# Conditional MLP kernel: last-batch normalisation tail shared between engines, new last-layer order, later release of the x staging slots, re-spaced weight splits

A Trainium2 kernel in raw Bass, reviewed for correctness before it was run.

## The reference

~~~python
import numpy as np
import jax
import jax.numpy as jnp
def _softmax(x, axis=-1):
    return jax.nn.softmax(x, axis=axis)
def _gelu(x):
    return jax.nn.gelu(x, approximate=True)
def _silu(x):
    return jax.nn.silu(x)
def _sigmoid(x):
    return jax.nn.sigmoid(x)
def _layernorm(x, axis=-1, eps=1e-05):
    m = jnp.mean(x, axis=axis, keepdims=True)
    v = jnp.var(x, axis=axis, keepdims=True)
    return (x - m) / jnp.sqrt(v + eps)
def _scatter_add(tgt, idx, src, axis=0):
    return tgt.at[idx].add(src)
def _segment_sum(src, seg, n):
    return jax.ops.segment_sum(src, seg, n)
kernel_name = 'mk_cond_seq_d1_seqx_r2_a484a7'
def setup_inputs(seed: int=0):
    np.random.seed(seed)
    _w = jnp.asarray
    def _rec_inputs():
        import jax
        import jax.numpy as jnp
        _rk = jax.random.key(seed)
        x = -7.109e-05 + 0.9999 * jax.random.normal(jax.random.fold_in(_rk, 1), (16, 512, 512), jnp.float32)
        _lenS = 512 - jax.random.randint(jax.random.fold_in(_rk, 7), (16,), 0, max(1, 512 // 4) + 1, jnp.int32)
        _lenS2 = 512 - jax.random.randint(jax.random.fold_in(_rk, 8), (16,), 0, max(1, 512 // 4) + 1, jnp.int32)
        itok_B_0_2 = jax.random.randint(jax.random.fold_in(_rk, 11), (16,), 0, 3, jnp.int32)
        return (x, itok_B_0_2)
    x, itok_B_0_2 = _rec_inputs()
    def _L0_cond_setup():
        import jax, jax.numpy as jnp
        import numpy as np
        H = 512
        EPS = 1e-05
        def _gelu(x):
            return jax.nn.gelu(x, approximate=False)
        key = jax.random.key(seed)
        ks = jax.random.split(key, 16)
        s = 1.0 / np.sqrt(H)
        inp = {'x': jax.random.normal(ks[0], (64, 512, H), dtype=jnp.float32), 'condition': jax.random.randint(ks[1], (64,), 0, 3), 'w1_nr': jax.random.normal(ks[2], (H, H), dtype=jnp.float32) * s, 'b1_nr': jnp.zeros((H,), dtype=jnp.float32), 'w2_nr': jax.random.normal(ks[3], (H, H), dtype=jnp.float32) * s, 'b2_nr': jnp.zeros((H,), dtype=jnp.float32), 'w1_tsr': jax.random.normal(ks[4], (H, H), dtype=jnp.float32) * s, 'b1_tsr': jnp.zeros((H,), dtype=jnp.float32), 'w2_tsr': jax.random.normal(ks[5], (H, H), dtype=jnp.float32) * s, 'b2_tsr': jnp.zeros((H,), dtype=jnp.float32), 'w1_sr': jax.random.normal(ks[6], (H, 2 * H), dtype=jnp.float32) * s, 'b1_sr': jnp.zeros((2 * H,), dtype=jnp.float32), 'w2_sr': jax.random.normal(ks[7], (2 * H, H), dtype=jnp.float32) * (1.0 / np.sqrt(2 * H)), 'b2_sr': jnp.zeros((H,), dtype=jnp.float32), 'w3_sr': jax.random.normal(ks[8], (H, H), dtype=jnp.float32) * s, 'b3_sr': jnp.zeros((H,), dtype=jnp.float32), 'gamma': jnp.ones((H,), dtype=jnp.float32), 'beta': jnp.zeros((H,), dtype=jnp.float32)}
        return inp
    _L0_cond_all = _L0_cond_setup()
    _L0_cond_in = {k: v for k, v in _L0_cond_all.items() if k in ('w1_nr', 'b1_nr', 'w2_nr', 'b2_nr', 'w1_tsr', 'b1_tsr', 'w2_tsr', 'b2_tsr', 'w1_sr', 'b1_sr', 'w2_sr', 'b2_sr', 'w3_sr', 'b3_sr', 'gamma', 'beta')}
    del _L0_cond_all
    return {'x': x, 'itok_B_0_2': itok_B_0_2, 'L0_cond_w1_nr': _L0_cond_in['w1_nr'], 'L0_cond_b1_nr': _L0_cond_in['b1_nr'], 'L0_cond_w2_nr': _L0_cond_in['w2_nr'], 'L0_cond_b2_nr': _L0_cond_in['b2_nr'], 'L0_cond_w1_tsr': _L0_cond_in['w1_tsr'], 'L0_cond_b1_tsr': _L0_cond_in['b1_tsr'], 'L0_cond_w2_tsr': _L0_cond_in['w2_tsr'], 'L0_cond_b2_tsr': _L0_cond_in['b2_tsr'], 'L0_cond_w1_sr': _L0_cond_in['w1_sr'], 'L0_cond_b1_sr': _L0_cond_in['b1_sr'], 'L0_cond_w2_sr': _L0_cond_in['w2_sr'], 'L0_cond_b2_sr': _L0_cond_in['b2_sr'], 'L0_cond_w3_sr': _L0_cond_in['w3_sr'], 'L0_cond_b3_sr': _L0_cond_in['b3_sr'], 'L0_cond_gamma': _L0_cond_in['gamma'], 'L0_cond_beta': _L0_cond_in['beta']}
def reference(x, itok_B_0_2, L0_cond_w1_nr, L0_cond_b1_nr, L0_cond_w2_nr, L0_cond_b2_nr, L0_cond_w1_tsr, L0_cond_b1_tsr, L0_cond_w2_tsr, L0_cond_b2_tsr, L0_cond_w1_sr, L0_cond_b1_sr, L0_cond_w2_sr, L0_cond_b2_sr, L0_cond_w3_sr, L0_cond_b3_sr, L0_cond_gamma, L0_cond_beta):
    import jax
    import jax.numpy as jnp
    def _L0_cond_ref(x, condition, w1_nr, b1_nr, w2_nr, b2_nr, w1_tsr, b1_tsr, w2_tsr, b2_tsr, w1_sr, b1_sr, w2_sr, b2_sr, w3_sr, b3_sr, gamma, beta):
        import jax, jax.numpy as jnp
        import numpy as np
        H = 512
        EPS = 1e-05
        def _gelu(x):
            return jax.nn.gelu(x, approximate=False)
        out_nr = _gelu(jnp.einsum('bth,hk->btk', x, w1_nr) + b1_nr)
        out_nr = jnp.einsum('bth,hk->btk', out_nr, w2_nr) + b2_nr
        out_tsr = _gelu(jnp.einsum('bth,hk->btk', x, w1_tsr) + b1_tsr)
        out_tsr = jnp.einsum('bth,hk->btk', out_tsr, w2_tsr) + b2_tsr
        h = _gelu(jnp.einsum('bth,hk->btk', x, w1_sr) + b1_sr)
        h = _gelu(jnp.einsum('bth,hk->btk', h, w2_sr) + b2_sr)
        out_sr = jnp.einsum('bth,hk->btk', h, w3_sr) + b3_sr
        c = condition[:, None, None]
        out = jnp.where(c == 0, out_nr, jnp.where(c == 1, out_tsr, jnp.where(c == 2, out_sr, jnp.zeros_like(x))))
        y = x + out
        mu = jnp.mean(y, axis=-1, keepdims=True)
        var = jnp.mean((y - mu) ** 2, axis=-1, keepdims=True)
        return (y - mu) * jax.lax.rsqrt(var + EPS) * gamma + beta
    x = _L0_cond_ref(x, itok_B_0_2, L0_cond_w1_nr, L0_cond_b1_nr, L0_cond_w2_nr, L0_cond_b2_nr, L0_cond_w1_tsr, L0_cond_b1_tsr, L0_cond_w2_tsr, L0_cond_b2_tsr, L0_cond_w1_sr, L0_cond_b1_sr, L0_cond_w2_sr, L0_cond_b2_sr, L0_cond_w3_sr, L0_cond_b3_sr, L0_cond_gamma, L0_cond_beta)
    return x
_drawn_inputs = setup_inputs
def setup_inputs(seed=0):
    import zlib
    import numpy as np
    out = dict(_drawn_inputs(seed))
    spreads = {'L0_cond_b1_nr': (0.0, 0.1),
     'L0_cond_b2_nr': (0.0, 0.1),
     'L0_cond_b1_tsr': (0.0, 0.332),
     'L0_cond_b2_tsr': (0.0, 0.1),
     'L0_cond_b1_sr': (0.0, 0.319),
     'L0_cond_b2_sr': (0.0, 0.1),
     'L0_cond_b3_sr': (0.0, 0.1),
     'L0_cond_gamma': (1.0, 0.2),
     'L0_cond_beta': (0.0, 0.1)}
    factors = {}
    for name, (base, spread) in spreads.items():
        noise = np.random.default_rng([zlib.crc32(name.encode()), seed]).standard_normal(out[name].shape)
        drawn = base * np.exp(spread * noise) if base else spread * noise
        out[name] = jnp.asarray(drawn.astype(out[name].dtype))
    for name, factor in factors.items():
        out[name] = (out[name] * factor).astype(out[name].dtype)
    return out
~~~

## The kernel before

This version passed the check below.

~~~python
from contextlib import ExitStack
import concourse.bass as bass
from concourse import mybir
P = 128
NBATCH = 16
T = 512
H = 512
HC = H // P
TT = T // P
EPS = 1e-5
NR, TSR, SR, NONE = 0, 1, 2, 3
W1, W2, W3 = {NR: 0, SR: 8, TSR: 28}, {NR: 4, SR: 16, TSR: 32}, {SR: 24}
N_WCHUNK = 36
B1, B2 = {NR: 0, TSR: 4, SR: 8}, {SR: 16}
N_BCOL = 20
R_GAMMA, R_BETA, N_ROW = 3, 4, 5
PAIRS = {"nr": 0, "sr": 4, "sr3": 12, "tsr": 14}
EARLY = [("x0", 0), ("nr", 0), ("x0", 1), ("nr", 1), ("nr", 2), ("nr", 3),
         ("sr", 0), ("sr", 1), ("sr", 2), ("sr", 3)]
EARLY_SLOTS = [0, 1, 2, 3, 4, 0, 1, 2, 3, 4]
N_PROLOGUE = 6
SR2 = [("sr", n) for n in range(4, 8)]
X1 = [("x1", 0), ("x1", 1)]
BY_GPSIMD = [("sr3", 0), ("sr3", 1)] + [("tsr", n) for n in range(4)]
def late_loads(kind):
    rest = list(zip(SR2 + BY_GPSIMD, [2, 0, 1, 2] + [0, 1, 2, 0, 1, 2]))
    x1 = list(zip(X1, [0, 1]))
    return x1 + rest if kind == NR else rest + x1
def conditional_mlp(nc, x, x_t, cond, weights, bias_cols, rows, out):
    fp32, fp32r, i32 = mybir.dt.float32, mybir.dt.float32r, mybir.dt.int32
    ALU, ACT = mybir.AluOpType, mybir.ActivationFunctionType
    ctx = ExitStack()
    with ctx:
        def sb(name, shape, dt=fp32):
            return ctx.enter_context(nc.sbuf_tensor(name, shape, dt))
        def sem(name):
            return ctx.enter_context(nc.semaphore(name))
        w_hi = sb("w_hi", [P, N_WCHUNK, H], fp32r)
        w_lo = sb("w_lo", [P, N_WCHUNK, H], fp32r)
        stage = sb("stage", [P, 3, 2, T])
        x_hi = sb("x_hi", [P, HC, T], fp32r)
        x_lo = sb("x_lo", [P, HC, T], fp32r)
        g_hi = sb("g_hi", [P, 4, T], fp32r)
        g_lo = sb("g_lo", [P, 4, T], fp32r)
        y = sb("y", [P, TT, H])
        row = sb("row", [P, N_ROW, H])
        bcol = sb("bcol", [P, N_BCOL])
        cond_sb = sb("cond_sb", [1, NBATCH], i32)
        bn = sb("bn", [P, TT, 6])
        mv = sb("mv", [P, TT, 2])
        var_eps = sb("var_eps", [P, TT])
        rstd = sb("rstd", [P, TT])
        power = sb("power", [P, TT])
        bank = [ctx.enter_context(nc.psum_tensor(f"bank{i}", [P, 512], fp32)) for i in range(8)]
        g_hi32 = g_hi[:, :, :].bitcast(fp32)
        x_hi32 = x_hi[:, :, :].bitcast(fp32)
        w_hi32 = w_hi[:, :, :].bitcast(fp32)
        s_const = sem("s_const")
        s_cond = sem("s_cond")
        s_row0 = sem("s_row0")
        s_rows = sem("s_rows")
        s_power = sem("s_power")
        s_full = [sem(f"s_full{i}") for i in range(5)]
        s_loaded = {item: sem(f"s_loaded_{item[0]}_{item[1]}") for item in BY_GPSIMD}
        s_hi = sem("s_hi")
        s_split = {g: sem(f"s_split_{g}") for g in ("x0", "x1", "nr", "sr", "sr3", "tsr")}
        s_xs = sem("s_xs")
        s_stage = sem("s_stage")
        s_h = sem("s_h")
        s_g = sem("s_g")
        s_gs = sem("s_gs")
        s_y = sem("s_y")
        s_acc = sem("s_acc")
        s_row = [sem(f"s_x_row{t}") for t in range(TT)]
        s_xb = sem("s_xb")
        s_ev = sem("s_ev")
        s_bn = sem("s_bn")
        s_mv = sem("s_mv")
        s_var = sem("s_var")
        s_own = sem("s_own")
        s_rstd = sem("s_rstd")
        s_rstd_end = sem("s_rstd_end")
        s_v = sem("s_v")
        s_v_end = sem("s_v_end")
        s_n = sem("s_n")
        s_fin = sem("s_fin")
        s_out = [sem(f"s_out{t}") for t in range(TT)]
        def take(eng, s, n=1):
            eng.wait_ge(s, n)
            eng.sem_inc(s, -n)
        def dispatch(eng, c, body):
            with eng.If_cmp(c, NR, "IS_EQ"):
                body(NR)
            with eng.Else():
                with eng.If_cmp(c, SR, "IS_EQ"):
                    body(SR)
                with eng.Else():
                    with eng.If_cmp(c, TSR, "IS_EQ"):
                        body(TSR)
                    with eng.Else():
                        body(NONE)
        def over_batches(eng, step):
            eng.wait_ge(s_cond, 16)
            c = eng.alloc_register(f"condition_{eng.engine.name}")
            eng.reg_load(c, cond_sb[0:1, 0:1])
            def run(b, first, last):
                def read_next():
                    if not last:
                        eng.reg_load(c, cond_sb[0:1, bass.ds(b + 1, 1)])
                dispatch(eng, c, step(read_next, first, last))
            run(0, True, False)
            with eng.Fori(1, NBATCH - 1) as b:
                run(b, False, False)
            run(NBATCH - 1, False, True)
        def slot(s):
            return stage[:, s, :, :] if s < 3 else y[:, 2 * (s - 3):2 * (s - 3) + 2, :]
        def n_hidden(kind):
            return {NR: 4, TSR: 4, SR: 8, NONE: 0}[kind]
        def hidden_bank(kind, j):
            if kind != SR:
                return j
            return (3, 2)[j] if j < 2 else 4 + (j - 2) % 4
        def operand(item):
            group, n = item
            if group in PAIRS:
                n += PAIRS[group]
            c = slice(2 * n, 2 * n + 2)
            if group in PAIRS:
                return w_hi[:, c, :], w_lo[:, c, :], w_hi32[:, c, :]
            return x_hi[:, c, :], x_lo[:, c, :], x_hi32[:, c, :]
        def slot_of(kind):
            return {**dict(zip(EARLY, EARLY_SLOTS)), **dict(late_loads(kind))}
        block = ctx.enter_context(nc.Block())
        @block.sync
        def _(eng):
            x_rows = x.rearrange("b (p c) h -> b p c h", c=TT)
            out_rows = out.rearrange("b (p c) h -> b p c h", c=TT)
            x_halves = x_t.rearrange("b f p n -> (b f) p n")
            def load_slot(s, src, full=None):
                eng.dma_start(slot(s), src.rearrange("p (c n) -> p c n", c=2)).then_inc(full or s_full[s], 16)
            def tile_of(dram, b, t):
                return dram[bass.ds(b, 1), :, t, :].rearrange("a p h -> p (a h)")
            def store(b, t):
                take(eng, s_fin)
                eng.dma_start(tile_of(out_rows, b, t), y[:, t, :]).then_inc(s_out[t], 16)
            def load_row(b, t):
                eng.dma_start(y[:, t, :], tile_of(x_rows, b, t)).then_inc(s_row[t], 16)
            def load_item(item, s, former):
                group, n = item
                if former:
                    eng.wait_ge(s_split[former[0]], former[1] + 1)
                load_slot(s, weights[PAIRS[group] + n] if group in PAIRS else x_halves[n + (2 if group == "x1" else 0)],
                          s_loaded.get(item))
            in_slot = {}
            for i, (item, s) in enumerate(zip(EARLY, EARLY_SLOTS)):
                load_item(item, s, in_slot.get(s))
                in_slot[s] = item
                if i == 3:
                    eng.dma_start(cond_sb[:, :], cond.rearrange("(a b) -> a b", a=1)).then_inc(s_cond, 16)
                    eng.dma_start(bcol[:, :], bias_cols).then_inc(s_const, 16)
                    eng.dma_start(row[0:1, :, :], rows.rearrange("(a r) h -> a r h", a=1)).then_inc(s_row0, 16)
            def body(kind):
                held = dict(in_slot)
                for i, (item, s) in enumerate(late_loads(kind)):
                    if i == 2:
                        for t in range(TT):
                            if t % 2 == 0:
                                y_item = in_slot[3 + t // 2]
                                eng.wait_ge(s_split[y_item[0]], y_item[1] + 1)
                            load_row(0, t)
                    load_item(item, s, held[s])
                    held[s] = item
                for f in range(2):
                    eng.wait_ge(s_split[held[f][0]], held[f][1] + 1)
            eng.wait_ge(s_cond, 16)
            c = eng.alloc_register("condition_SP")
            eng.reg_load(c, cond_sb[0:1, 0:1])
            dispatch(eng, c, body)
            def step(b, last=False):
                if not last:
                    for f in range(2):
                        take(eng, s_stage)
                        load_slot(f, x_halves[bass.ds(b * 2 + (2 + f), 1), :, :].rearrange("a p n -> p (a n)"))
                def reload(t):
                    take(eng, s_out[t], 16)
                    load_row(b, t)
                for t in range(TT):
                    store(b - 1, t)
                    if t >= 2:
                        reload(t - 2)
                reload(2)
                reload(3)
            with eng.Fori(1, NBATCH - 1) as b:
                step(b)
            step(NBATCH - 1, True)
            for t in range(TT):
                store(NBATCH - 1, t)
            for t in range(TT):
                take(eng, s_out[t], 16)
        @block.tensor
        def _(eng):
            def product(dst, a_hi, a_lo, b_hi, b_lo, first, final):
                eng.matmul(dst, a_hi, b_hi, start=first, stop=False)
                eng.matmul(dst, a_hi, b_lo, start=False, stop=False)
                return eng.matmul(dst, a_lo, b_hi, start=False, stop=final)
            def layer1(kind, j, staged=False):
                dst, n = bank[hidden_bank(kind, j)][:, :], bass.ts(j % HC, P)
                wide = 2 if kind == SR else 1
                for c in range(HC):
                    if staged and c % 2 == 0:
                        eng.wait_ge(s_split["x0"], c // 2 + 1)
                        eng.wait_ge(s_split["nr"], c // 2 + 1)
                    w = W1[kind] + wide * c + j // HC
                    last = product(dst, w_hi[:, w, n], w_lo[:, w, n], x_hi[:, c, :], x_lo[:, c, :], c == 0, c == HC - 1)
                last.then_inc(s_h, 1)
            def layer2_sr(j, i):
                w, n = W2[SR] + j, bass.ts(i, P)
                return product(bank[i][:, :], w_hi[:, w, n], w_lo[:, w, n], g_hi[:, j % 4, :], g_lo[:, j % 4, :], j == 0, j == 7)
            def last_layer(w, claim, last):
                def add(j, t):
                    n = bass.ts(t, P)
                    return product(bank[4 + t][:, :], g_hi[:, j, n], g_lo[:, j, n], w_hi[:, w + j, :], w_lo[:, w + j, :], j == 0, j == HC - 1)
                order = ([(j, t) for t in range(2) for j in range(3)] + [(3, 0), (3, 1)] +
                         [(j, t) for t in range(2, 4) for j in range(4)] if last else
                         [(j, t) for j in range(2) for t in range(TT)] + [(j, t) for t in range(TT) for j in (2, 3)])
                seen = 0
                for j, t in order:
                    if j == seen:
                        take(eng, s_gs)
                        seen += 1
                    if claim and j == 0:
                        take(eng, s_acc)
                    sums = add(j, t)
                    if j == HC - 1:
                        sums.then_inc(s_y, 1)
            def step(read_next, first, last):
                def body(kind):
                    if not first:
                        for f in range(2):
                            take(eng, s_xs)
                            eng.sem_inc(s_stage, 1)
                    if kind == NONE:
                        read_next()
                        return
                    if kind == SR:
                        eng.wait_ge(s_split["sr"], 4)
                    if kind == TSR:
                        eng.wait_ge(s_split["tsr"], 4)
                    if first and kind != NR:
                        eng.wait_ge(s_split["x0"], 2)
                    if kind != SR:
                        for j in range(HC):
                            layer1(kind, j, staged=first and kind == NR and j == 0)
                            if j == 0:
                                read_next()
                        if kind == NR:
                            eng.wait_ge(s_split["nr"], 4)
                        last_layer(W2[kind], claim=True, last=last)
                        return
                    for j in range(4):
                        if j == 2:
                            take(eng, s_acc, 4)
                        layer1(kind, j)
                        if j == 0:
                            read_next()
                    for j in range(6):
                        if j % 2 == 0:
                            eng.wait_ge(s_split["sr"], 5 + j // 2)
                        if j != 1:
                            take(eng, s_gs)
                        for i in range(HC):
                            if j == 0 and i == 2:
                                take(eng, s_gs)
                            layer2_sr(j, i)
                        if j + 4 < 8:
                            layer1(kind, j + 4)
                    eng.wait_ge(s_split["sr"], 8)
                    take(eng, s_gs, 2)
                    for i in range(HC):
                        layer2_sr(6, i)
                        layer2_sr(7, i).then_inc(s_h, 1)
                    eng.wait_ge(s_split["sr3"], 2)
                    last_layer(W3[SR], claim=False, last=last)
                return body
            eng.sem_inc(s_acc, 4)
            over_batches(eng, step)
        @block.scalar
        def _(eng):
            def hi_slot(s, dst):
                take(eng, s_full[s], 16)
                eng.copy(dst, slot(s)).then_inc(s_hi, 1)
            def split_item(item, s):
                hi_slot(s, operand(item)[0])
            def gelu(psum, slot, col, landed=1):
                if landed:
                    take(eng, s_h, landed)
                b = bcol[:, col:col + 1]
                eng.activation(g_hi[:, slot, :], psum, ACT.Gelu, bias=b)
                eng.activation(psum, psum, ACT.Gelu, bias=b).then_inc(s_g, 1)
            def step(read_next, first, last):
                def body(kind):
                    def split(items):
                        for item in items if first else []:
                            split_item(item, slot_of(kind)[item])
                    read_next()
                    split(EARLY[6:7] if kind == NR else EARLY[6:] + SR2)
                    for j in range(n_hidden(kind)):
                        gelu(bank[hidden_bank(kind, j)][:, :], j % 4, B1[kind] + j)
                        if kind == NR:
                            split((EARLY[7:9], EARLY[9:10], [], [])[j])
                    split(X1)
                    if not first and not last:
                        for f in range(2):
                            hi_slot(f, x_hi[:, 2 * f:2 * f + 2, :])
                    if kind == NR:
                        split(SR2)
                    if kind == SR:
                        for i in range(HC):
                            gelu(bank[i][:, :], i, B2[SR] + i, (1, 1, 2, 0)[i])
                    for t in range(0 if last else TT):
                        take(eng, s_v)
                        take(eng, s_rstd)
                        eng.activation(y[:, t, :], y[:, t, :], ACT.Copy, scale=rstd[:, t:t + 1]).then_inc(s_n, 1)
                return body
            for item, s in zip(EARLY[:N_PROLOGUE], EARLY_SLOTS):
                split_item(item, s)
            eng.wait_ge(s_const, 16)
            over_batches(eng, step)
        @block.vector
        def _(eng):
            def lo_slot(s, lo, hi32):
                take(eng, s_hi)
                return eng.tensor_tensor(lo, slot(s), hi32, ALU.subtract)
            def split_item(item, s):
                _, lo, hi32 = operand(item)
                lo_slot(s, lo, hi32).then_inc(s_split[item[0]], 1)
            def lo_chunk(psum, slot):
                take(eng, s_g)
                eng.tensor_tensor(g_lo[:, slot, :], psum, g_hi32[:, slot, :], ALU.subtract).then_inc(s_gs, 1)
            def residual(kind, t):
                take(eng, s_xb)
                if kind != NONE:
                    take(eng, s_y)
                    eng.tensor_tensor(y[:, t, :], bank[4 + t][:, :], y[:, t, :], ALU.add).then_inc(s_ev, 1)
            def stats(kind, t):
                if kind != NONE:
                    take(eng, s_ev)
                    eng.sem_inc(s_acc, 1)
                eng.bn_stats(bn[:, t, :], y[:, t, :]).then_inc(s_bn, 1)
            def moments(kind, t):
                take(eng, s_bn)
                eng.bn_aggr(mv[:, t, :], bn[:, t, :]).then_inc(s_mv, 1)
            def centre(kind, t, done):
                take(eng, s_mv)
                eng.sem_inc(s_var, 1)
                eng.scalar_tensor_tensor(out=y[:, t, :], in0=y[:, t, :], scalar=mv[:, t, 0:1], in1=row[:, R_GAMMA, :],
                                         op0=ALU.subtract, op1=ALU.mult).then_inc(done, 1)
            def finish(t):
                take(eng, s_v_end)
                take(eng, s_rstd_end)
                eng.scalar_tensor_tensor(out=y[:, t, :], in0=y[:, t, :], scalar=rstd[:, t:t + 1], in1=row[:, R_BETA, :],
                                         op0=ALU.mult, op1=ALU.add).then_inc(s_fin, 1)
            def step(read_next, first, last):
                def body(kind):
                    def split(items):
                        for item in items if first else []:
                            split_item(item, slot_of(kind)[item])
                    read_next()
                    split(EARLY[6:7] if kind == NR else EARLY[6:] + SR2)
                    for j in range(n_hidden(kind)):
                        lo_chunk(bank[hidden_bank(kind, j)][:, :], j % 4)
                        if kind == NR:
                            split((EARLY[7:9], EARLY[9:10], [], [])[j])
                    split(X1)
                    if first:
                        eng.wait_ge(s_split["x1"], 2)
                        eng.sem_inc(s_xs, 2)
                    elif not last:
                        for f in range(2):
                            c = slice(2 * f, 2 * f + 2)
                            lo_slot(f, x_lo[:, c, :], x_hi32[:, c, :]).then_inc(s_xs, 1)
                    if kind == NR:
                        split(SR2[:2])
                    if kind == SR:
                        for i in range(HC):
                            lo_chunk(bank[i][:, :], i)
                    if first:
                        eng.wait_ge(s_rows, 1)
                    if last:
                        for t in range(TT + 1):
                            if t < TT:
                                residual(kind, t)
                            if t > 0:
                                centre(kind, t - 1, s_v_end)
                            if t < TT:
                                stats(kind, t)
                                moments(kind, t)
                            if t > 0:
                                finish(t - 1)
                        return
                    for t in range(0, TT, 2):
                        residual(kind, t)
                        residual(kind, t + 1)
                        stats(kind, t)
                        stats(kind, t + 1)
                        moments(kind, t)
                        moments(kind, t + 1)
                        centre(kind, t, s_v)
                        centre(kind, t + 1, s_v)
                        if kind == NR:
                            split(SR2[2 + t // 2:3 + t // 2])
                return body
            for item, s in zip(EARLY[:N_PROLOGUE], EARLY_SLOTS):
                split_item(item, s)
            over_batches(eng, step)
        @block.gpsimd
        def _(eng):
            eng.memset(power[:, :], -0.5).then_inc(s_power, 1)
            eng.wait_ge(s_power, 1)
            eng.wait_ge(s_row0, 16)
            eng.partition_broadcast(row[:, :, :].rearrange("p r h -> p (r h)"), row[0:1, :, :].rearrange("p r h -> p (r h)"),
                                    P).then_inc(s_rows, 1)
            eng.wait_ge(s_rows, 1)
            def step(read_next, first, last):
                def body(kind):
                    read_next()
                    def split_items():
                        for item in BY_GPSIMD:
                            hi, lo, hi32 = operand(item)
                            s = slot_of(kind)[item]
                            eng.wait_ge(s_loaded[item], 16)
                            eng.tensor_scalar(hi, slot(s), 1.0, 0.0, ALU.mult, ALU.add).then_inc(s_own, 1)
                            take(eng, s_own)
                            eng.tensor_tensor(lo, slot(s), hi32, ALU.subtract).then_inc(s_split[item[0]], 1)
                    for t in range(TT):
                        take(eng, s_row[t], 16)
                        if kind == NONE:
                            eng.sem_inc(s_xb, 1)
                        else:
                            eng.tensor_tensor(y[:, t, :], y[:, t, :], row[:, kind, :], ALU.add).then_inc(s_xb, 1)
                    if first and kind != NR:
                        split_items()
                    n = 1 if last else 2
                    for t in range(0, TT, n):
                        take(eng, s_var, n)
                        eng.tensor_scalar(var_eps[:, t:t + n], mv[:, t:t + n, 1], EPS, None, ALU.add).then_inc(s_own, 1)
                        take(eng, s_own)
                        eng.tensor_tensor(rstd[:, t:t + n], var_eps[:, t:t + n], power[:, t:t + n], ALU.pow).then_inc(
                            s_rstd_end if last else s_rstd, n)
                    for t in range(0 if last else TT):
                        take(eng, s_n)
                        eng.tensor_tensor(y[:, t, :], y[:, t, :], row[:, R_BETA, :], ALU.add).then_inc(s_fin, 1)
                    if first and kind == NR:
                        split_items()
                return body
            over_batches(eng, step)
def kernel(x, itok_B_0_2, L0_cond_w1_nr, L0_cond_b1_nr, L0_cond_w2_nr, L0_cond_b2_nr, L0_cond_w1_tsr, L0_cond_b1_tsr,
           L0_cond_w2_tsr, L0_cond_b2_tsr, L0_cond_w1_sr, L0_cond_b1_sr, L0_cond_w2_sr, L0_cond_b2_sr, L0_cond_w3_sr,
           L0_cond_b3_sr, L0_cond_gamma, L0_cond_beta):
    import numpy as np
    import concourse.bacc as bacc
    from concourse.bass_utils import run_bass_kernel_spmd
    x = np.ascontiguousarray(x)
    def by_column(w):
        h, n = w.shape
        return np.asarray(w).reshape(P, HC, n // H, H).transpose(1, 2, 0, 3).reshape(-1, P, H)
    def by_chunk(w):
        return np.asarray(w).reshape(-1, P, H)
    chunks = np.concatenate([
        by_column(L0_cond_w1_nr), by_chunk(L0_cond_w2_nr), by_column(L0_cond_w1_sr), by_chunk(L0_cond_w2_sr),
        by_chunk(L0_cond_w3_sr), by_column(L0_cond_w1_tsr), by_chunk(L0_cond_w2_tsr)])
    arrays = {
        "x": x,
        "x_t": np.ascontiguousarray(
            x.reshape(NBATCH, P, TT, P, HC).transpose(0, 4, 3, 2, 1).reshape(NBATCH, 2, 2, P, T).transpose(0, 1, 3, 2, 4)
        ).reshape(NBATCH, 2, P, 2 * T),
        "cond": np.ascontiguousarray(itok_B_0_2),
        "weights": np.ascontiguousarray(chunks.reshape(N_WCHUNK // 2, 2, P, H).transpose(0, 2, 1, 3)).reshape(-1, P, 2 * H),
        "bias_cols": np.ascontiguousarray(np.concatenate([
            np.asarray(L0_cond_b1_nr), np.asarray(L0_cond_b1_tsr), np.asarray(L0_cond_b1_sr), np.asarray(L0_cond_b2_sr)]).reshape(N_BCOL, P).T),
        "rows": np.stack([np.asarray(a) for a in (L0_cond_b2_nr, L0_cond_b2_tsr, L0_cond_b3_sr, L0_cond_gamma, L0_cond_beta)]),
    }
    nc = bacc.Bacc("TRN2", target_bir_lowering=False, num_devices=1)
    args = [nc.dram_tensor(n, a.shape, mybir.dt.from_np(a.dtype), kind="ExternalInput").ap() for n, a in arrays.items()]
    out = nc.dram_tensor("out", x.shape, mybir.dt.float32, kind="ExternalOutput").ap()
    conditional_mlp(nc, *args, out)
    result = run_bass_kernel_spmd(nc, [arrays], core_ids=[0])
    return result.results[0]["out"]
~~~

## The change

The last batch's tail is spread over three engines. VectorE only adds the residual, takes the statistics and centres; ScalarE and GpSimd scale and shift row tiles 0 to 2, and VectorE finishes tile 3 itself. The last layer of that batch starts all four accumulators on hidden chunk 0, so TensorE has work while later chunks are being prepared. TensorE also keeps its bookkeeping on `s_xs` and `s_stage` behind its first layer-1 group, and VectorE moves part of the `sr` weight splitting later in an NR first batch.

~~~diff
--- before.py
+++ after.py
@@ -219,10 +219,10 @@
             def last_layer(w, claim, last):
                 def add(j, t):
                     n = bass.ts(t, P)
                     return product(bank[4 + t][:, :], g_hi[:, j, n], g_lo[:, j, n], w_hi[:, w + j, :], w_lo[:, w + j, :], j == 0, j == HC - 1)
-                order = ([(j, t) for t in range(2) for j in range(3)] + [(3, 0), (3, 1)] +
-                         [(j, t) for t in range(2, 4) for j in range(4)] if last else
+                order = ([(0, 0), (0, 1), (0, 2), (0, 3), (1, 0), (1, 1), (2, 0), (3, 0), (2, 1), (3, 1)] +
+                         [(j, t) for t in (2, 3) for j in (1, 2, 3)] if last else
                          [(j, t) for j in range(2) for t in range(TT)] + [(j, t) for t in range(TT) for j in (2, 3)])
                 seen = 0
                 for j, t in order:
                     if j == seen:
@@ -234,14 +234,17 @@
                     if j == HC - 1:
                         sums.then_inc(s_y, 1)
             def step(read_next, first, last):
                 def body(kind):
+                    def taken():
+                        if not first:
+                            eng.sem_inc(s_xs, -2)
+                            eng.sem_inc(s_stage, 2)
+                        read_next()
                     if not first:
-                        for f in range(2):
-                            take(eng, s_xs)
-                            eng.sem_inc(s_stage, 1)
+                        eng.wait_ge(s_xs, 2)
                     if kind == NONE:
-                        read_next()
+                        taken()
                         return
                     if kind == SR:
                         eng.wait_ge(s_split["sr"], 4)
                     if kind == TSR:
@@ -251,9 +254,9 @@
                     if kind != SR:
                         for j in range(HC):
                             layer1(kind, j, staged=first and kind == NR and j == 0)
                             if j == 0:
-                                read_next()
+                                taken()
                         if kind == NR:
                             eng.wait_ge(s_split["nr"], 4)
                         last_layer(W2[kind], claim=True, last=last)
                         return
@@ -261,9 +264,9 @@
                         if j == 2:
                             take(eng, s_acc, 4)
                         layer1(kind, j)
                         if j == 0:
-                            read_next()
+                            taken()
                     for j in range(6):
                         if j % 2 == 0:
                             eng.wait_ge(s_split["sr"], 5 + j // 2)
                         if j != 1:
@@ -316,9 +319,9 @@
                         split(SR2)
                     if kind == SR:
                         for i in range(HC):
                             gelu(bank[i][:, :], i, B2[SR] + i, (1, 1, 2, 0)[i])
-                    for t in range(0 if last else TT):
+                    for t in range(TT - 1 if last else TT):
                         take(eng, s_v)
                         take(eng, s_rstd)
                         eng.activation(y[:, t, :], y[:, t, :], ACT.Copy, scale=rstd[:, t:t + 1]).then_inc(s_n, 1)
                 return body
@@ -379,25 +382,21 @@
                         for f in range(2):
                             c = slice(2 * f, 2 * f + 2)
                             lo_slot(f, x_lo[:, c, :], x_hi32[:, c, :]).then_inc(s_xs, 1)
                     if kind == NR:
-                        split(SR2[:2])
+                        split(SR2[:1])
                     if kind == SR:
                         for i in range(HC):
                             lo_chunk(bank[i][:, :], i)
                     if first:
                         eng.wait_ge(s_rows, 1)
                     if last:
-                        for t in range(TT + 1):
-                            if t < TT:
-                                residual(kind, t)
-                            if t > 0:
-                                centre(kind, t - 1, s_v_end)
-                            if t < TT:
-                                stats(kind, t)
-                                moments(kind, t)
-                            if t > 0:
-                                finish(t - 1)
+                        for t in range(TT):
+                            residual(kind, t)
+                            stats(kind, t)
+                            moments(kind, t)
+                            centre(kind, t, s_v if t < TT - 1 else s_v_end)
+                        finish(TT - 1)
                         return
                     for t in range(0, TT, 2):
                         residual(kind, t)
                         residual(kind, t + 1)
@@ -407,9 +406,9 @@
                         moments(kind, t + 1)
                         centre(kind, t, s_v)
                         centre(kind, t + 1, s_v)
                         if kind == NR:
-                            split(SR2[2 + t // 2:3 + t // 2])
+                            split(SR2[1:2] if t == 0 else SR2[2:])
                 return body
             for item, s in zip(EARLY[:N_PROLOGUE], EARLY_SLOTS):
                 split_item(item, s)
             over_batches(eng, step)
@@ -439,18 +438,29 @@
                         else:
                             eng.tensor_tensor(y[:, t, :], y[:, t, :], row[:, kind, :], ALU.add).then_inc(s_xb, 1)
                     if first and kind != NR:
                         split_items()
-                    n = 1 if last else 2
-                    for t in range(0, TT, n):
+                    def deviations(t, n, done):
                         take(eng, s_var, n)
                         eng.tensor_scalar(var_eps[:, t:t + n], mv[:, t:t + n, 1], EPS, None, ALU.add).then_inc(s_own, 1)
                         take(eng, s_own)
-                        eng.tensor_tensor(rstd[:, t:t + n], var_eps[:, t:t + n], power[:, t:t + n], ALU.pow).then_inc(
-                            s_rstd_end if last else s_rstd, n)
-                    for t in range(0 if last else TT):
+                        eng.tensor_tensor(rstd[:, t:t + n], var_eps[:, t:t + n], power[:, t:t + n], ALU.pow).then_inc(done, n)
+                    def shift(t):
                         take(eng, s_n)
                         eng.tensor_tensor(y[:, t, :], y[:, t, :], row[:, R_BETA, :], ALU.add).then_inc(s_fin, 1)
+                    if last:
+                        deviations(0, 1, s_rstd)
+                        deviations(1, 1, s_rstd)
+                        shift(0)
+                        deviations(2, 1, s_rstd)
+                        shift(1)
+                        deviations(3, 1, s_rstd_end)
+                        shift(2)
+                    else:
+                        deviations(0, 2, s_rstd)
+                        deviations(2, 2, s_rstd)
+                        for t in range(TT):
+                            shift(t)
                     if first and kind == NR:
                         split_items()
                 return body
             over_batches(eng, step)
~~~

## The check

The check is the build for the chip, then a run in the instruction-level simulator with its race detector on. The run must end, and the outputs must be finite and agree with the reference within bounds. The ways it can end:

A. it passes
B. a data race: two accesses to the same memory (SBUF, PSUM or DRAM) that nothing orders, a PSUM bank conflict among them
C. a semaphore race: a wait that different increments can meet, or an increment or clear that is not ordered with a wait and can change what the wait sees
D. deadlock or hang: instructions wait on each other for ever, whether the build finds the cycle, the simulator stops, or the run times out
E. NaN or inf turns up in an output or on the way
F. wrong values: finite, but they differ from the reference by more than the check allows
G. a read of memory that was never written or still holds another tile's data, or an access out of bounds
H. the build refuses the kernel: no space, an operand or instruction that the hardware rules do not allow, or a check of the builder such as low-precision accumulation
I. the chip stops the program with an error

## The review, before the run

**`s_xs` and `s_stage`.** TensorE now waits `eng.wait_ge(s_xs, 2)` and subtracts 2 in `taken()`, after `layer1(kind, 0)`. The next increments of `s_xs` need a chain: `s_stage`, SP's load, `s_full`, ScalarE's hi copy, `s_hi`, VectorE's lo. That chain starts after the subtraction, so the count cannot mix batches. In the batches after the first, slots 0 and 1 have no reader left once `s_xs` is 2; for the first batch, SP's waits on `s_split` of the items held in these slots, before `step(1)`, see to that. SP takes 1 twice from the `+2`. The waits now ahead of the release (`sr` ≥ 4, `tsr` ≥ 4) depend on loads that SP issued before `step(1)`, so no cycle arises.

**`x_hi`/`x_lo`.** ScalarE overwrites `x_hi` only after taking `s_h` for every hidden chunk. VectorE writes `x_lo` after `s_hi`. Safe, and unchanged.

**Last-layer order.** The sequence of j is 0,0,0,0,1,1,2,3,2,3,1,2,3,1,2,3. `seen` advances at the first 0, 1, 2 and 3, giving four takes of `s_gs`. Each t begins with j=0 (`start`) and ends with j=3 (`stop`) in its own bank `4 + t`. Claims on `s_acc` and increments of `s_y` both run in order t=0..3. Safe.

**SR2 splits in an NR first batch.** `("sr", 7)` goes to slot 2, whose former item `("sr", 4)` is split by `split(SR2[:1])` before the residuals. ScalarE can therefore finish all four hi copies before its `s_v` loop. VectorE takes `s_hi` as 1 + 1 + 2 = 4 in the same order. No deadlock.

**Last-batch counts.**
- `s_v`: 3 increments, 3 takes; `s_v_end`: 1 and 1.
- `s_rstd`: 3 and 3; `s_rstd_end`: 1 and 1.
- `s_n`: 3 and 3.
- `s_var`: 4 and 4.
- `s_fin`: 3 from `shift` plus 1 from `finish(TT - 1)`, against 4 takes by SP.

All balance, and GpSimd's interleaving has no circular wait.

**`s_fin` deserves the least trust.** SP runs `store(NBATCH - 1, t)` for t=0..3. Each is `take(eng, s_fin)`, a wait for at least 1, followed by a DMA of `y[:, t, :]`. The code assumes that the n-th increment means tile n.

Before the change, all four last-batch increments came from VectorE, in order. Now tiles 0 to 2 come from GpSimd's `shift` and tile 3 from VectorE's `finish`. `finish(3)` waits on `s_v_end`, VectorE's own, and on `s_rstd_end`, raised by `deviations(3, 1, s_rstd_end)`. GpSimd's program runs `deviations(3, ...)`, then `shift(2)`. `finish(3)` is thus ordered after `shift(1)` was issued, but nothing orders it against `shift(2)`.

Once `s_rstd_end` is raised, both run together. By the Trainium skill's GPSIMD Engine Reference, a two-input elementwise op costs about 2.6 cycles per element at 1.2 GHz, so `shift(2)` over 512 columns takes roughly 1.1 µs. VectorE's op over 512 fp32 should take about 0.7 µs. ScalarE's copy of tile 2 is probably ready by then, since `rstd[2]` was produced before `shift(1)`. VectorE's increment can therefore easily land first.

SP's take for tile 2 is then met by tile 3's increment, and the DMA reads `y[:, 2, :]` while GpSimd is still adding beta. Whichever comes first in one run, the wait for tile 2 can be met by either of two unordered increments. The underlying memory hazard is DMA read against GpSimd write of `y[:, 2, :]`. The semaphore ambiguity precedes it, so it is the likelier first report. A separate semaphore for tile 3, as was done for `s_v_end` and `s_rstd_end`, would close it.

**Other checks.** `mv`, `rstd` and `var_eps` use separate columns per t, and the previous batch's readers finish before `s_xb`. Shapes, dtypes and allocations are unchanged. The arithmetic for tiles 0 to 2 is that of the other batches, and that of tile 3 is the old tail's.

Chances: A 0.05, B 0.21, C 0.66, D 0.03, E 0.005, F 0.025, G 0.01, H 0.005, I 0.005.

Forecast: C

## The result

The version failed with a semaphore race.

~~~text
SemaphoreRace: SP (I-328) waits for semaphore $145 s_fin >= 1, which can be met by Pool (I-4406) (incremented it to 1) and also by DVE (I-3734) (incremented it to 2): on hardware the wait may pass after either.
~~~

## The repair

A later version passed the same check. Against the failing version:

~~~diff
--- before.py
+++ after.py
@@ -84,6 +84,7 @@
         s_v_end = sem("s_v_end")
         s_n = sem("s_n")
         s_fin = sem("s_fin")
+        s_fin_end = sem("s_fin_end")
         s_out = [sem(f"s_out{t}") for t in range(TT)]
         def take(eng, s, n=1):
             eng.wait_ge(s, n)
@@ -140,8 +141,8 @@
                 eng.dma_start(slot(s), src.rearrange("p (c n) -> p c n", c=2)).then_inc(full or s_full[s], 16)
             def tile_of(dram, b, t):
                 return dram[bass.ds(b, 1), :, t, :].rearrange("a p h -> p (a h)")
-            def store(b, t):
-                take(eng, s_fin)
+            def store(b, t, finished=s_fin):
+                take(eng, finished)
                 eng.dma_start(tile_of(out_rows, b, t), y[:, t, :]).then_inc(s_out[t], 16)
             def load_row(b, t):
                 eng.dma_start(y[:, t, :], tile_of(x_rows, b, t)).then_inc(s_row[t], 16)
@@ -194,7 +195,7 @@
                 step(b)
             step(NBATCH - 1, True)
             for t in range(TT):
-                store(NBATCH - 1, t)
+                store(NBATCH - 1, t, s_fin if t < TT - 1 else s_fin_end)
             for t in range(TT):
                 take(eng, s_out[t], 16)
         @block.tensor
@@ -362,7 +363,7 @@
                 take(eng, s_v_end)
                 take(eng, s_rstd_end)
                 eng.scalar_tensor_tensor(out=y[:, t, :], in0=y[:, t, :], scalar=rstd[:, t:t + 1], in1=row[:, R_BETA, :],
-                                         op0=ALU.mult, op1=ALU.add).then_inc(s_fin, 1)
+                                         op0=ALU.mult, op1=ALU.add).then_inc(s_fin_end, 1)
             def step(read_next, first, last):
                 def body(kind):
                     def split(items):
~~~

## Which parts matter

Each of these was run through the same check:

- only the part of the repair at lines 87 to 87 (from `s_out = [sem(f"s_out{t}") for t in range(TT)]`) of the failing version: failed with a semaphore race, as before
- only the part of the repair at lines 143 to 144 (from `def store(b, t):`) of the failing version: failed with a semaphore race, as before
- the repair without its part at lines 197 to 197 (from `store(NBATCH - 1, t)`) of the failing version: deadlocked ("DeadlockException: Deadlock detected! / simulate(): machine quiescent with 5 timeline(s) still parked — deadlock: /   core 0 I-331: parked on SemWait { wait: SyncWait { sync_type: semaphore, id: 145, ant_name: Some("s_fin"), wait_mode: sem_ge_imm, wait_value: Some(1), wait_reg: None }, receive_overhead_ns: 0 }")
- the repair without its part at lines 365 to 365 (from `op0=ALU.mult, op1=ALU.add).then_inc(s_fin, 1)`) of the failing version: failed with a semaphore race, as before

## Why

**The fault.** In the last batch `s_fin` has two producers and one order of takes. GpSimd's `shift(t)` ends in `.then_inc(s_fin, 1)` for tiles 0, 1 and 2. VectorE's `finish(TT - 1)` ends in `op0=ALU.mult, op1=ALU.add).then_inc(s_fin, 1)` for tile 3. SP calls `store(NBATCH - 1, t)` for t = 0 to 3, and each call starts with `take(eng, s_fin)`, a wait for at least 1 and a subtraction of 1. The wait carries no tile number, so SP relies on the increments arriving in tile order.

Nothing enforces that order between tiles 2 and 3. GpSimd's program runs `deviations(3, 1, s_rstd_end)` and then `shift(2)`. VectorE's `finish(3)` needs only `s_v_end`, which VectorE itself raises in `centre`, and `s_rstd_end`. Once `s_rstd_end` is raised, `shift(2)` on GpSimd still waits for ScalarE's `s_n` and `finish(3)` on VectorE for `s_v_end`, but neither waits for the other.

The message shows this: Pool raised `s_fin` to 1 and DVE raised it to 2, and SP's wait for at least 1 could be met by either. In that run Pool's increment came first, and the checker objects because this order is not guaranteed.

**Which wait.** The code makes it tile 2's. In the run without the part at line 197, SP parks at I-331 on `s_fin`. There `s_fin` gets three last-batch increments for four takes, so I-331 is the wait for tile 3. Each `store` writes three instructions (wait, subtraction, DMA), so I-328 would be the wait for tile 2. This holds if the numbering is the same in both builds, which nothing shown proves.

The earlier version had no such ambiguity in this tail, since all four last-batch increments came from VectorE in tile order.

**The repair.** It gives tile 3 its own semaphore. The part at line 365 sends VectorE's increment to `s_fin_end`, and the part at line 197 makes SP's last store wait there. The other two parts declare the semaphore and give `store` a parameter for it. The runs show:
- The declaration alone, or the parameter alone, leaves the race, because neither changes what is raised or waited on.
- Without the part at line 365 the race stays, because VectorE still raises `s_fin`.
- Without the part at line 197 the kernel deadlocks. In code order SP has taken `s_fin` for tiles 0 to 2 and waits on it a fourth time; `finish(3)`, the only increment still owed to that tile, goes to `s_fin_end`. The other four parked timelines are not shown.

So the parts at lines 197 and 365 must come together. Leaving out only the declaration or only the parameter was not run; the remaining code would then use an undefined name or pass an argument that `store` does not accept.

This is a cure. The third last-batch take of `s_fin` can now be met only by `shift(2)`, so the DMA of `y[:, 2, :]` follows the addition of beta.

The new last-layer order, `taken()`, the moved `sr` splits and, apart from tile 3's semaphore, the three-engine tail stand unchanged in the version that passed. They have nothing to do with this failure beyond the tail having moved three of the four increments to GpSimd.

**Not settled.** No run shows which increment would come first on a chip, or what values a swapped order would give.

## On a chip

Yes, it could do harm: if VectorE's increment came first, SP's wait for tile 2 of the last batch could pass early and its DMA could read `y[:, 2, :]` while it still lacked all or part of beta; the output would then be wrong with nothing in the code to report it. This rests on the code and on the tool's statement that "on hardware the wait may pass after either". The Trainium skill's GPSIMD Engine Reference, which puts a two-input elementwise op there at about half VectorE's speed, makes that order plausible, but no chip run is shown.

## The review in hindsight

The review was right. The deciding step was asking who increments `s_fin` as well as how often: the counts balanced at three plus one against four takes, yet the producers had become two engines. It then read GpSimd's order, `deviations(3, ...)` before `shift(2)`, and found "nothing orders it against `shift(2)`". It also proposed the separate semaphore for tile 3 that the repair uses.

One order that the review thought easily possible was not the order of this run, which does not refute it. The review said "VectorE's increment can therefore easily land first", but the message has Pool raising the semaphore to 1 and DVE then raising it to 2. The timing took ScalarE's copy of tile 2 to be "probably ready"; a later copy would only have held `shift(2)` back. The forecast did not depend on it, since the review added that either increment could meet the wait, whichever came first.

## What to carry to other kernels

When work that signals a shared counting semaphore is split between engines, balanced counts are not enough: check that every wait can be met only by the increment it is meant for. A consumer that takes one count per tile needs the increments in tile order, and two engines give that only if something orders them. Giving the second producer its own semaphore cured it here, but the increment and its wait must move together; in the runs above, moving only the increment deadlocked the kernel.
